# Reordering of the prologue across PE, ACT and DVE: first-batch attention, w3 magnitude sums and ternary weight preparation

A Trainium2 kernel in raw Bass, reviewed for correctness before it was run.

## The reference

~~~python
import numpy as np
import jax
import jax.numpy as jnp
def _softmax(x, axis=-1):
    return jax.nn.softmax(x, axis=axis)
def _gelu(x):
    return jax.nn.gelu(x, approximate=True)
def _silu(x):
    return jax.nn.silu(x)
def _sigmoid(x):
    return jax.nn.sigmoid(x)
def _layernorm(x, axis=-1, eps=1e-05):
    m = jnp.mean(x, axis=axis, keepdims=True)
    v = jnp.var(x, axis=axis, keepdims=True)
    return (x - m) / jnp.sqrt(v + eps)
def _scatter_add(tgt, idx, src, axis=0):
    return tgt.at[idx].add(src)
def _segment_sum(src, seg, n):
    return jax.ops.segment_sum(src, seg, n)
kernel_name = 'mk_seq_preln_d1_jaxref_r8_f9bb3d'
def setup_inputs(seed: int=0):
    np.random.seed(seed)
    _w = jnp.asarray
    def _L0_attn_setup():
        import jax, jax.numpy as jnp
        import numpy as np
        B, T, D, W = (2, 1024, 256, 128)
        PAD = -1.0
        key = jax.random.key(seed)
        k1, k2, k3 = jax.random.split(key, 3)
        x = jax.random.normal(k1, (B, T, D), jnp.float32)
        w_attn = jax.random.normal(k2, (3 * D, D), jnp.float32) * 0.02
        w_o = jax.random.normal(k3, (D, D), jnp.float32) * 0.02
        return {'x': x, 'w_attn': w_attn, 'w_o': w_o}
    _L0_attn_in = _L0_attn_setup()
    def _L0_ffn_setup():
        import jax, jax.numpy as jnp
        import numpy as np
        EPS = 1e-08
        def _quantize(w):
            gamma = jnp.mean(jnp.abs(w))
            return jnp.clip(jnp.round(w / (gamma + EPS)), -1.0, 1.0)
        def _bitlinear(x, w):
            return jnp.matmul(x, _quantize(w).T)
        key = jax.random.key(seed)
        k1, k2, k3, k4 = jax.random.split(key, 4)
        d, h = (256, 704)
        x = jax.random.normal(k1, (4, 256, d), dtype=jnp.float32)
        w1 = jax.random.normal(k2, (h, d), dtype=jnp.float32)
        w2 = jax.random.normal(k3, (h, d), dtype=jnp.float32)
        w3 = jax.random.normal(k4, (d, h), dtype=jnp.float32)
        return {'x': x, 'w1': w1, 'w2': w2, 'w3': w3}
    _L0_ffn_in = _L0_ffn_setup()
    _d = {'L0_attn_x': _L0_attn_in['x'], 'L0_attn_w_attn': _L0_attn_in['w_attn'], 'L0_attn_w_o': _L0_attn_in['w_o'], 'L0_ffn_w1': _L0_ffn_in['w1'], 'L0_ffn_w2': _L0_ffn_in['w2'], 'L0_ffn_w3': _L0_ffn_in['w3']}
    _x0 = _d['L0_attn_x']
    _d['L0_attn_x'] = jax.random.normal(jax.random.fold_in(jax.random.key(seed), 1), (8, 512, 256), dtype=_x0.dtype)
    del _x0
    return _d
def reference(L0_attn_x, L0_attn_w_attn, L0_attn_w_o, L0_ffn_w1, L0_ffn_w2, L0_ffn_w3):
    def _L0_attn_ref(x, w_attn, w_o):
        import jax, jax.numpy as jnp
        import numpy as np
        B, T, D, W = (2, 1024, 256, 128)
        PAD = -1.0
        Bn, Tn, Dn = x.shape
        w = Tn // W
        qkv = x @ w_attn.T
        q, k, v = jnp.split(qkv, 3, axis=-1)
        q = q / W
        bq = q.reshape(Bn, w, W, Dn)
        bk = k.reshape(Bn, w, W, Dn)
        bv = v.reshape(Bn, w, W, Dn)
        pad_blk = jnp.full((Bn, 1, W, Dn), PAD, dtype=x.dtype)
        bk_prev = jnp.concatenate([pad_blk, bk[:, :-1]], axis=1)
        bv_prev = jnp.concatenate([pad_blk, bv[:, :-1]], axis=1)
        bk2 = jnp.concatenate([bk_prev, bk], axis=2)
        bv2 = jnp.concatenate([bv_prev, bv], axis=2)
        t = jnp.arange(Tn, dtype=jnp.int32).reshape(w, W)
        t_prev = jnp.concatenate([jnp.full((1, W), -1, jnp.int32), t[:-1]], axis=0)
        tj = jnp.concatenate([t_prev, t], axis=1)
        ti = t[:, :, None]
        tjb = tj[:, None, :]
        keep = (ti >= tjb) & (ti <= tjb + W) & (tjb != -1)
        sim = jnp.einsum('bwie,bwje->bwij', bq, bk2)
        sim = jnp.where(keep[None], sim, 0.0)
        attn = jnp.square(jax.nn.relu(sim))
        out = jnp.einsum('bwij,bwje->bwie', attn, bv2)
        out = out.reshape(Bn, Tn, Dn)
        return out @ w_o.T
    def _L0_ffn_ref(x, w1, w2, w3):
        import jax, jax.numpy as jnp
        import numpy as np
        EPS = 1e-08
        def _quantize(w):
            gamma = jnp.mean(jnp.abs(w))
            return jnp.clip(jnp.round(w / (gamma + EPS)), -1.0, 1.0)
        def _bitlinear(x, w):
            return jnp.matmul(x, _quantize(w).T)
        x1 = _bitlinear(x, w1)
        x2 = _bitlinear(x, w2)
        hidden = jax.nn.sigmoid(x1) * x2
        return _bitlinear(hidden, w3)
    x = L0_attn_x
    x = x + _L0_attn_ref(_layernorm(x, axis=-1), L0_attn_w_attn, L0_attn_w_o)
    x = x + _L0_ffn_ref(_layernorm(x, axis=-1), L0_ffn_w1, L0_ffn_w2, L0_ffn_w3)
    return x
_drawn_inputs = setup_inputs
def setup_inputs(seed=0):
    import zlib
    import numpy as np
    out = dict(_drawn_inputs(seed))
    spreads = {}
    factors = {'L0_attn_w_attn': 8.0, 'L0_attn_w_o': 8.0}
    for name, (base, spread) in spreads.items():
        noise = np.random.default_rng([zlib.crc32(name.encode()), seed]).standard_normal(out[name].shape)
        drawn = base * np.exp(spread * noise) if base else spread * noise
        out[name] = jnp.asarray(drawn.astype(out[name].dtype))
    for name, factor in factors.items():
        out[name] = (out[name] * factor).astype(out[name].dtype)
    return out
~~~

## The kernel before

This version passed the check below.

Parts that the change does not touch are left out, as marked.

~~~python
from contextlib import ExitStack
import concourse.bass as bass
from concourse import mybir
P = 128
F32 = mybir.dt.float32
F32R = mybir.dt.float32r
BF16 = mybir.dt.bfloat16
ALU = mybir.AluOpType
ACT = mybir.ActivationFunctionType
AX_X = mybir.AxisListType.X
LN_EPS = 1e-5
QUANT_EPS = 1e-8
BIG = 3.4028234663852886e38
ZT, UV, SC, YA, XT, X2T = range(6)
A_USES = 12
FIRST_TURNS = {(0, XT): 0, (0, ZT): 2, (0, UV): 4, (1, XT): 6, (0, SC): 8, (1, ZT): 10, (0, YA): 12, (1, UV): 14,
               (0, X2T): 16}
FIRST_HIGHS = {(0, XT): 0, (0, ZT): 2, (0, UV): 4, (1, XT): 6, (1, ZT): 8, (1, UV): 10, (0, X2T): 12}
def turn_of(b, stage, last):
    if isinstance(b, int) and (b, stage) in FIRST_TURNS:
        return FIRST_TURNS[b, stage]
    if stage == XT:
# ... lines 23 to 34 left out
def build(nc, x, w_attn, w_o, w1, w2, w3, out):
    B, T, D = x.shape
    H = w1.shape[0]
    NB = T // P
    KD = D // P
    HC = H // P
    TAIL = H - HC * P
    assert NB == 4 and KD == 2 and TAIL == 64 and T == 512
    XB = NB * D
    NCH = 2 * HC + 1
    NU = HC + 1
    PS = 2
    WINDOW = float(P)
    x_dram = x.rearrange("b (j p) d -> p b j d", p=P)
    out_dram = out.rearrange("b (j p) d -> p b j d", p=P)
    with ExitStack() as ctx:
        def sb(name, shape, dt=F32):
            return ctx.enter_context(nc.sbuf_tensor(name, shape, dt))
        def bank(name):
            return ctx.enter_context(nc.psum_tensor(name, [P, 512], F32))
        def sem(name):
            return ctx.enter_context(nc.semaphore(name))
# ... lines 57 to 59 left out
        woT = sb("woT", [P, KD, D])
        w12_n = sb("w12_n", [P, NCH, D])
        w3_n = sb("w3_n", [P, KD, H])
        m_hi, m_lo = sb("m_hi", [P, KD, D], F32R), sb("m_lo", [P, KD, D], F32R)
        wvo_hi, wvo_lo = sb("wvo_hi", [P, KD, D], F32R), sb("wvo_lo", [P, KD, D], F32R)
        above12, below12 = sb("above12", [P, NCH, D], BF16), sb("below12", [P, NCH, D], BF16)
        H3 = (HC + 1) * P
        above3, below3 = sb("above3", [P, KD, H3], BF16), sb("below3", [P, KD, H3], BF16)
# ... lines 68 to 70 left out
        abs_total = sb("abs_total", [P, 3])
        thr, nthr = sb("thr", [P, 4]), sb("nthr", [P, 4])
        ident = sb("ident", [P, P])
        ident_bf, nident_bf = sb("ident_bf", [P, P], BF16), sb("nident_bf", [P, P], BF16)
# ... lines 75 to 130 left out
        N_FILLS = len(FILLS12) + KD * (HC + 1) // 4
        FILL_BANKS = [up_bank[0][0], up_bank[0][1], up_bank[1][0], up_bank[1][1], up_bank[0][0], up_bank[1][0],
# ... lines 133 to 136 left out
        def ternary_blocks(n):
            lo, hi = fill_range(n)
            if n < len(FILLS12):
                return [(above12[:, c, k * P:(k + 1) * P], below12[:, c, k * P:(k + 1) * P])
                        for k, c in (divmod(i, NCH) for i in range(lo, hi))]
            return [(above3[:, k, c * P:(c + 1) * P], below3[:, k, c * P:(c + 1) * P])
# ... lines 143 to 158 left out
        def _(sp):
            sp.dma_start(xblk(0, 0, 2).rearrange("p (j d) -> p j d", j=2), x_dram[:, 0, 0:2]).then_inc(x0_half_loaded, 16)
            sp.dma_start(wat[:, 0:2 * KD, :], w_attn[0:2 * D, :].rearrange("(c p) d -> p c d", p=P)).then_inc(wat_loaded, 16)
            sp.wait_ge(x_loaded, 16)
            sp.dma_start(w12_n[:, 0:HC, :], w1[0:HC * P, :].rearrange("(c p) d -> p c d", p=P)).then_inc(w1_loaded, 16)
            sp.dma_start(w12_n[TAIL:P, 2 * HC, :], w1[HC * P:H, :]).then_inc(w1_loaded, 16)
            sp.dma_start(xblk(1, 0, NB).rearrange("p (j d) -> p j d", j=NB), x_dram[:, 1]).then_inc(x_loaded, 16)
            sp.dma_start(w12_n[:, HC:2 * HC, :], w2[0:HC * P, :].rearrange("(c p) d -> p c d", p=P)).then_inc(w2_loaded, 16)
            sp.dma_start(w12_n[0:TAIL, 2 * HC, :], w2[HC * P:H, :]).then_inc(w2_loaded, 16)
            sp.dma_start(w3_n[:, :, :], w3.rearrange("(c p) h -> p c h", p=P)).then_inc(w3_loaded, 16)
            with sp.Fori(2, B) as i:
# ... lines 170 to 184 left out
        def _(pe):
# ... lines 186 to 243 left out
            AT = {(0, 0): (0, 0), (0, 1): (0, P), (1, 1): (0, 2 * P), (1, 2): (0, 3 * P),
                  (3, 3): (1, P), (2, 2): (1, 2 * P), (2, 3): (1, 3 * P)}
            def attend(b):
                for h in range(2):
                    bk = a_take(b, YA, h, need=UV)
                    pe.wait_ge(at_lo_ready, b * 2 + h + 1)
                    for i in (2 * h, 2 * h + 1):
                        terms = []
                        for j in ([i - 1] if i else []) + [i]:
                            g, c = AT[(j, i)]
                            terms.append((at_hi[:, g, c:c + P], at_lo[:, g, c:c + P], u_hi[:, j, :], u_lo[:, j, :]))
                        last = three(bk[:, (i % 2) * D:(i % 2 + 1) * D], terms)
                    last.then_inc(a_full, 1)
            def up(b, n):
                if isinstance(b, int) and b == 0 and n in (0, 1):
                    pe.wait_ge(prep_drained, len(FILLS12) - (n == 0))
                if n == 0:
                    pe.wait_ge(a_drained, turn_of(b, X2T, B - 1) + 2)
                if not (isinstance(b, int) and b == 0 and n < 2):
                    pe.wait_ge(hid_ready, b * NU + n - 1)
                chunks = [n, HC + n] if n < HC else [2 * HC]
                for g, c in enumerate(chunks):
                    at = 0
                    for k in range(KD):
                        for part in (x2T_hi, x2T_lo):
                            last = pe.matmul(up_bank[n % 2][g][:, :], w12T[:, k, c, :], part[:, k, :],
                                             start=(at == 0), stop=(at == 2 * KD - 1))
                            at += 1
                last.then_inc(up_full, 1)
            def down(b, n, tokens=range(NB)):
                if isinstance(b, int) and b == B - 1 and n >= NU - 2:
                    pe.wait_ge(hid_lo_last, n - (NU - 2) + 1)
                else:
                    pe.wait_ge(hid_lo_ready, b * NU + n + 1)
                if n == HC:
                    pe.wait_ge(hid_hi_ready, b * (NU + 1) + NU + 1)
                for j in tokens:
                    if n == 0 and j % 2 == 0 and not (isinstance(b, int) and b == 0):
                        pe.wait_ge(out_ready, b * 2 + j // 2 - 1)
                    js = slice(j * P, (j + 1) * P)
                    parts = [hid_hi[:, n, js], hid_lo[:, n, js]] if n < HC else [tail_st[:, js]]
                    for q, part in enumerate(parts):
                        last = pe.matmul(d_bank[j // 2][:, (j % 2) * D:(j % 2 + 1) * D], part, w3T[:, n, :],
                                         start=(n == 0 and j % 2 == 0 and q == 0), stop=(n == NU - 1 and q == len(parts) - 1),
                                         skip_group_check=True)
                    if n == NU - 1 and j % 2 == 1:
                        last.then_inc(d_full, 1)
            def turn_ternary(ns):
                for n in ns:
                    before = [m for m in range(n) if FILL_BANKS[m] is FILL_BANKS[n]]
                    if before:
                        pe.wait_ge(prep_drained, before[-1] + 1)
                    for q, (hi, lo) in enumerate(ternary_blocks(n)):
                        o = FILL_BANKS[n][:, q * P:(q + 1) * P]
                        pe.matmul(o, hi, ident_bf[:, :], start=True, stop=False)
                        last = pe.matmul(o, lo, nident_bf[:, :], start=False, stop=True)
                    last.then_inc(prep_full, 1)
            def compose(bk, lhs, rhs):
                for k in range(KD):
                    for c in range(KD):
                        last = pe.matmul(bk[:, k * D:(k + 1) * D], lhs(c)[:, k * P:(k + 1) * P], rhs(c),
                                         start=(c == 0), stop=(c == KD - 1))
                last.then_inc(comp_full, 1)
            def abs_sum(w):
                c0, c1 = w * PS, (w + 1) * PS
                pe.wait_ge(part_ready, c1)
                pe.matmul(d_bank[1][:, c0:c1], ones[:, :], abs_part[:, c0:c1], start=True, stop=True).then_inc(comp_full, 1)
            pe.wait_ge(zeroed, 3)
            for _ in range(10):
                pe.matmul(up_bank[0][0][:, 0:P], ones[:, :], ones[:, :], start=True, stop=True)
            pe.wait_ge(wat_loaded, 16)
            compose(d_bank[0], lambda c: wat[:, c, :], lambda c: wat[:, KD + c, :])
            pe.wait_ge(consts_ready, 1)
            pe.wait_ge(wo_loaded, 16)
            for e in range(KD):
                for c in range(KD):
                    last = pe.transpose(d_bank[1][:, e * D + c * P:e * D + (c + 1) * P], wo_n[:, c, e * P:(e + 1) * P],
                                        ident[:, :])
            last.then_inc(comp_full, 1)
            turn(0, XT, xn1, xn1_ready)
            pe.wait_ge(wo_turned, 1)
            pe.wait_ge(wv_loaded, 16)
            pe.wait_ge(comp_done, 1)
            compose(d_bank[0], lambda c: wat[:, 2 * KD + c, :], lambda c: woT[:, c, :])
            z_products(0)
            abs_sum(0)
            pe.wait_ge(comp_done, 2)
            u_products(0)
            turn(1, XT, xn1, xn1_ready)
            abs_sum(1)
            scores(0)
            z_products(1)
            pe.wait_ge(consts_ready, 3)
            pe.wait_ge(ternary_ready, 2)
            turn_ternary((0, 1))
            attend(0)
            abs_sum(2)
            u_products(1)
            pe.wait_ge(ternary_ready, 4)
            turn_ternary((2,))
            pe.wait_ge(total_ready, 3)
            turn(0, X2T, xn2, xn2_ready)
            pe.wait_ge(tails_ready, 2)
            turn_ternary(range(3, len(FILLS12)))
            def step(a, f, ahead, begun=False):
                if not begun:
                    z_products(a)
                up(f, 0)
                if not begun:
                    u_products(a)
                if begun:
                    pe.wait_ge(ternary_ready, 6)
                    pe.wait_ge(below3_ready, 2)
                    turn_ternary((len(FILLS12), len(FILLS12) + 1))
                up(f, 1)
                if begun:
                    turn_ternary((len(FILLS12) + 2,))
                up(f, 2)
                scores(a)
                up(f, 3)
                up(f, 4)
                attend(a)
                if begun:
                    pe.wait_ge(prep_drained, N_FILLS)
                down(f, 0)
                up(f, 5)
                if ahead:
                    turn(a + 1, XT, xn1, xn1_ready)
                down(f, 1)
                down(f, 2)
                down(f, 3)
                if ahead:
                    down(f, 4, (0,))
                    turn(a, X2T, xn2, xn2_ready, (0,))
                    down(f, 4, (1, 2))
                    turn(a, X2T, xn2, xn2_ready, (1,))
                    down(f, 4, (3,))
                else:
                    turn(a, X2T, xn2, xn2_ready, (0,))
                    turn(a, X2T, xn2, xn2_ready, (1,))
                    down(f, 4)
                down(f, 5)
            step(1, 0, True, begun=True)
            with pe.Fori(2, B - 1) as i:
                step(i, i - 1, True)
            step(B - 1, B - 2, False)
            last = B - 1
            for n in (0, 1, 2):
                up(last, n)
            down(last, 0)
            for n in (3, 4, 5):
                up(last, n)
            down(last, 1)
            down(last, 2)
            for tokens in ((0, 1), (2, 3)):
                for n in (3, 4, 5):
                    down(last, n, tokens)
        @block.scalar
        def _(act):
            def high_pair(b, stage, dst, halves=range(2)):
                for h in halves:
                    act.wait_ge(a_full, turn_of(b, stage, B - 1) + h + 1)
                    act.activation(dst(h), bank_of(b, stage, h)[:, :], ACT.Copy).then_inc(a_hi, 1)
            def x_high(b):
                high_pair(b, XT, lambda k: xT_of(b)[0][:, k, :])
            def z_high(b):
                high_pair(b, ZT, lambda m: z_hi[:, m, :])
            def u_high(b, halves=range(2)):
                high_pair(b, UV, lambda h: u_hi[:, 2 * h:2 * h + 2, :].rearrange("p j d -> p (j d)"), halves)
            def x2_high(b):
                high_pair(b, X2T, lambda k: x2T_hi[:, k, :])
            def squares(b, h):
                cols = slice(0, 512) if h == 0 else slice(P, 512)
                act.wait_ge(a_drained, turn_of(b, SC, B - 1) + h + 1)
                if not (isinstance(b, int) and b == 0):
                    act.wait_ge(at_lo_ready, b * 2 + h - 1)
                act.activation(sc_sq[:, h, cols], sc_pos[:, h, cols], ACT.Square, scale=1.0 / WINDOW).then_inc(sq_ready, 1)
                act.activation(at_hi[:, h, cols], sc_pos[:, h, cols], ACT.Square, scale=1.0 / WINDOW).then_inc(at_hi_ready, 1)
            def gates(b, n):
                act.wait_ge(up_full, b * NU + n + 1)
                if not (isinstance(b, int) and b == 0 and n < 2):
                    act.wait_ge(hid_ready, b * NU + n - 1)
                if n < HC:
                    g = act.activation(gate[:, n % 2, :], up_bank[n % 2][0][:, :], ACT.Sigmoid)
                else:
                    g = act.activation(gate[0:TAIL, n % 2, :], up_bank[n % 2][0][TAIL:P, :], ACT.Sigmoid)
                g.then_inc(gate_ready, 1)
            def hid_high(b, n):
                act.wait_ge(hid_ready, b * NU + n + 1)
                if n < HC:
                    act.activation(hid_hi[:, n, :], hid[:, n % 2, :], ACT.Copy).then_inc(hid_hi_ready, 1)
                else:
                    act.activation(tail_hi[0:TAIL, :], hid[0:TAIL, n % 2, :], ACT.Copy).then_inc(hid_hi_ready, 1)
            def tail_stack(b):
                act.activation(tail_st[TAIL:P, :], hid[0:TAIL, HC % 2, :], ACT.Copy).then_inc(hid_hi_ready, 1)
            def drain_ternary(ns):
                for n in ns:
                    act.wait_ge(prep_full, n + 1)
                    lo, hi = fill_range(n)
                    dst = w12T[:, :, :, :].rearrange("p k c q -> p (k c q)") if n < len(FILLS12) else \
                        w3T[:, :, :].rearrange("p c d -> p (c d)")
                    act.activation(dst[:, lo * P:hi * P], FILL_BANKS[n][:, 0:(hi - lo) * P], ACT.Copy)\
                       .then_inc(prep_drained, 1)
            def abs_sums(col, c, n, rows):
                act.activation(above12[rows, c:c + n, :].rearrange("p c d -> p (c d)"),
                               w12_n[rows, c:c + n, :].rearrange("p c d -> p (c d)"), ACT.Abs,
                               accum_out=abs_part[rows, col:col + 1]).then_inc(part_ready, 1)
            act.dma_start(xblk(0, 2, 2).rearrange("p (j d) -> p j d", j=2), x_dram[:, 0, 2:4]).then_inc(x_loaded, 16)
            act.dma_start(wo_n[:, :, :], w_o.rearrange("(c p) d -> p c d", p=P)).then_inc(wo_loaded, 16)
            act.dma_start(wat[:, 2 * KD:3 * KD, :], w_attn[2 * D:3 * D, :].rearrange("(c p) d -> p c d", p=P))\
               .then_inc(wv_loaded, 16)
            act.wait_ge(comp_full, 1)
            act.activation(m_hi[:, :, :].rearrange("p k d -> p (k d)"), d_bank[0][:, :], ACT.Copy).then_inc(comp_hi, 1)
            act.wait_ge(comp_full, 2)
            act.activation(woT[:, :, :].rearrange("p k d -> p (k d)"), d_bank[1][:, :], ACT.Copy).then_inc(wo_turned, 1)
            x_high(0)
            act.wait_ge(part_zeroed, 1)
            act.wait_ge(w1_loaded, 32)
            abs_sums(0, 0, HC, slice(0, P))
            act.wait_ge(comp_full, 3)
            act.activation(wvo_hi[:, :, :].rearrange("p k d -> p (k d)"), d_bank[0][:, :], ACT.Copy).then_inc(comp_hi, 1)
            abs_sums(1, 2 * HC, 1, slice(TAIL, P))
            z_high(0)
            act.wait_ge(w2_loaded, 32)
            abs_sums(PS, HC, HC, slice(0, P))
            u_high(0, (0,))
            abs_sums(PS + 1, 2 * HC, 1, slice(0, TAIL))
            u_high(0, (1,))
            x_high(1)
            squares(0, 0)
            squares(0, 1)
            z_high(1)
            drain_ternary((0, 1))
            act.wait_ge(w3_loaded, 16)
            for k in range(KD):
                act.activation(above3[:, k, 0:H], w3_n[:, k, :], ACT.Abs, accum_out=abs_part[:, 2 * PS + k:2 * PS + k + 1])\
                   .then_inc(part_ready, 1)
            u_high(1)
            drain_ternary((2,))
            x2_high(0)
            drain_ternary(range(3, len(FILLS12)))
            def step(a, f, ahead, begun=False):
                if not begun:
                    z_high(a)
                gates(f, 0)
                if not begun:
                    u_high(a, (0,))
                hid_high(f, 0)
                if not begun:
                    u_high(a, (1,))
                if begun:
                    drain_ternary((len(FILLS12), len(FILLS12) + 1))
                for n in (1, 2):
                    gates(f, n)
                    hid_high(f, n)
                    if begun and n == 1:
                        drain_ternary((len(FILLS12) + 2,))
                squares(a, 0)
                squares(a, 1)
                for n in (3, 4):
                    gates(f, n)
                    hid_high(f, n)
                gates(f, 5)
                if ahead:
                    x_high(a + 1)
                hid_high(f, 5)
                tail_stack(f)
                x2_high(a)
            step(1, 0, True, begun=True)
            with act.Fori(2, B - 1) as i:
                step(i, i - 1, True)
            step(B - 1, B - 2, False)
            last = B - 1
            for n in range(NU - 1):
                gates(last, n)
                if n < NU - 2:
                    hid_high(last, n)
            gates(last, NU - 1)
            hid_high(last, NU - 2)
            hid_high(last, NU - 1)
            tail_stack(last)
        @block.vector
        def _(dve):
            def block_stats(b, stats, stats_done, blocks=range(NB)):
                for j in blocks:
                    dve.bn_stats(stats[:, j, :], xblk(b, j)).then_inc(stats_done, 1)
            def moments(b, stats, stats_done, mv, mv_ready, blocks=range(NB)):
                wait_alone(dve, stats_done, b * NB + blocks[-1] + 1)
                for j in blocks:
                    dve.bn_aggr(mv[:, j, :], stats[:, j, :]).then_inc(mv_ready, 1)
            def normalise(b, mv, rstd, rstd_ready, piece, xn, xn_ready, blocks=range(NB)):
                dve.wait_ge(rstd_ready, piece)
                for j in blocks:
                    dve.tensor_scalar(xn[:, j, :], xblk(b, j), mv[:, j, 0:1], rstd[:, j:j + 1],
                                      ALU.subtract, ALU.mult).then_inc(xn_ready, 1)
            def low(b, stage, h, hi, dst):
                dve.wait_ge(a_hi, highs_of(b, stage, B - 1) + h + 1)
                dve.tensor_tensor(dst, bank_of(b, stage, h)[:, :], hi.bitcast(F32), ALU.subtract).then_inc(a_drained, 1)
            def x_low(b):
                for k in range(KD):
                    low(b, XT, k, xT_of(b)[0][:, k, :], xT_of(b)[1][:, k, :])
            def z_low(b, chunks=range(KD)):
                for m in chunks:
                    low(b, ZT, m, z_hi[:, m, :], z_lo[:, m, :])
            def u_low(b, halves=range(2)):
                for h in halves:
                    hs = slice(2 * h, 2 * h + 2)
                    low(b, UV, h, u_hi[:, hs, :].rearrange("p j d -> p (j d)"),
                        u_lo[:, hs, :].rearrange("p j d -> p (j d)"))
            def x2_low(b):
                for k in range(KD):
                    low(b, X2T, k, x2T_hi[:, k, :], x2T_lo[:, k, :])
            def mask(b, h):
                dve.wait_ge(a_full, turn_of(b, SC, B - 1) + h + 1)
                if not (isinstance(b, int) and b == 0):
                    dve.wait_ge(at_hi_ready, b * 2 + h - 1)
                cap = cap01[:, :, :, :].rearrange("p a c q -> p (a c q)") if h == 0 else \
                    cap23[:, :, :].rearrange("p a q -> p (a q)")
                cols = slice(0, 512) if h == 0 else slice(P, 512)
                dve.scalar_tensor_tensor(out=sc_pos[:, h, cols], in0=a_bank[h][:, cols], scalar=0.0, in1=cap,
                                         op0=ALU.max, op1=ALU.min).then_inc(a_drained, 1)
            def add_attention(b):
                for h in range(2):
                    dve.wait_ge(a_full, turn_of(b, YA, B - 1) + h + 1)
                    dve.tensor_tensor(xblk(b, 2 * h, 2), a_bank[h][:, :], xblk(b, 2 * h, 2), ALU.add).then_inc(a_drained, 1)
                    if h == 1:
                        moments(b, stats2, stats2_done, mv2, mv2_ready, (0, 1))
                    wait_alone(dve, a_drained, turn_of(b, YA, B - 1) + h + 1)
                    block_stats(b, stats2, stats2_done, (2 * h, 2 * h + 1))
                moments(b, stats2, stats2_done, mv2, mv2_ready, (2, 3))
            def hidden(b, n):
                dve.wait_ge(gate_ready, b * NU + n + 1)
                if not (isinstance(b, int) and b == 0 and n < 2):
                    dve.wait_ge(hid_lo_ready, b * NU + n - 1)
                if n == HC % 2 and not (isinstance(b, int) and b == 0):
                    dve.wait_ge(hid_hi_ready, b * (NU + 1))
                rows = slice(0, P) if n < HC else slice(0, TAIL)
                dve.tensor_tensor(hid[rows, n % 2, :], up_bank[n % 2][1 if n < HC else 0][rows, :], gate[rows, n % 2, :],
                                  ALU.mult).then_inc(hid_ready, 1)
            def add_ffn(b):
                for h in range(2):
                    dve.wait_ge(d_full, b * 2 + h + 1)
                    dve.tensor_tensor(xblk(b, 2 * h, 2), d_bank[h][:, :], xblk(b, 2 * h, 2), ALU.add).then_inc(out_ready, 1)
            dve.memset(abs_part[:, :], 0.0).then_inc(part_zeroed, 1)
            for h, loaded in enumerate((x0_half_loaded, x_loaded)):
                dve.wait_ge(loaded, 16)
                block_stats(0, stats1, stats1_done, (2 * h, 2 * h + 1))
                moments(0, stats1, stats1_done, mv1, mv1_ready, (2 * h, 2 * h + 1))
            for h in range(2):
                normalise(0, mv1, rstd1, rstd1_ready, h + 1, xn1, xn1_ready, (2 * h, 2 * h + 1))
            dve.wait_ge(comp_hi, 1)
            dve.tensor_tensor(m_lo[:, :, :].rearrange("p k d -> p (k d)"), d_bank[0][:, :],
                              m_hi[:, :, :].rearrange("p k d -> p (k d)").bitcast(F32), ALU.subtract).then_inc(comp_done, 1)
            x_low(0)
            dve.wait_ge(x_loaded, 32)
            block_stats(1, stats1, stats1_done)
            moments(1, stats1, stats1_done, mv1, mv1_ready)
            dve.wait_ge(comp_hi, 2)
            dve.tensor_tensor(wvo_lo[:, :, :].rearrange("p k d -> p (k d)"), d_bank[0][:, :],
                              wvo_hi[:, :, :].rearrange("p k d -> p (k d)").bitcast(F32), ALU.subtract).then_inc(comp_done, 1)
            def thresholds(w, tail_rows=None):
                dve.wait_ge(comp_full, 4 + w)
                dve.tensor_reduce(abs_total[:, w:w + 1], d_bank[1][:, w * PS:(w + 1) * PS], AX_X, ALU.add)\
                   .then_inc(total_ready, 1)
                dve.wait_ge(total_ready, w + 1)
                half_mean, half_eps = 0.5 / (H * D), 0.5 * QUANT_EPS
                for t, sign in ((thr, 1.0), (nthr, -1.0)):
                    for rows, c in [(slice(0, P), w)] + ([(tail_rows, 3)] if tail_rows else []):
                        dve.tensor_scalar(t[rows, c:c + 1], abs_total[rows, w:w + 1], sign * half_mean, sign * half_eps,
                                          ALU.mult, ALU.add).then_inc(thr_ready, 1)
            def compare(out, src, t, c, op):
                dve.tensor_scalar(out, src, t[:, c:c + 1], None, op).then_inc(ternary_ready, 1)
            z_low(0, (0,))
            thresholds(0, slice(TAIL, P))
            z_low(0, (1,))
            normalise(1, mv1, rstd1, rstd1_ready, 3, xn1, xn1_ready)
            u_low(0, (0,))
            dve.wait_ge(thr_ready, 4)
            compare(above12[:, 0:HC, :], w12_n[:, 0:HC, :], thr, 0, ALU.is_gt)
            u_low(0, (1,))
            x_low(1)
            dve.wait_ge(caps_ready, 4)
            mask(0, 0)
            thresholds(1, slice(0, TAIL))
            mask(0, 1)
            compare(below12[:, 0:HC, :], w12_n[:, 0:HC, :], nthr, 0, ALU.is_lt)
            dve.wait_ge(thr_ready, 8)
            compare(above12[:, HC:2 * HC, :], w12_n[:, HC:2 * HC, :], thr, 1, ALU.is_gt)
            z_low(1, (0,))
            compare(below12[:, HC:2 * HC, :], w12_n[:, HC:2 * HC, :], nthr, 1, ALU.is_lt)
            z_low(1, (1,))
            add_attention(0)
            thresholds(2)
            normalise(0, mv2, rstd2, rstd2_ready, 1, xn2, xn2_ready, (0, 1))
            normalise(0, mv2, rstd2, rstd2_ready, 2, xn2, xn2_ready, (2, 3))
            u_low(1)
            x2_low(0)
            dve.wait_ge(thr_ready, 10)
            compare(above3[:, :, 0:H], w3_n[:, :, :], thr, 2, ALU.is_gt)
            compare(above3[:, :, H:H3], w3_n[:, :, HC * P:H], thr, 2, ALU.is_gt)
            def step(a, f, ahead, begun=False):
                if not begun:
                    z_low(a)
                hidden(f, 0)
                if ahead:
                    wait_alone(dve, x_loaded, 16 * a + 32)
                    block_stats(a + 1, stats1, stats1_done)
                    moments(a + 1, stats1, stats1_done, mv1, mv1_ready)
                if not begun:
                    u_low(a)
                hidden(f, 1)
                if ahead:
                    normalise(a + 1, mv1, rstd1, rstd1_ready, a + 3, xn1, xn1_ready)
                hidden(f, 2)
                mask(a, 0)
                mask(a, 1)
                hidden(f, 3)
                hidden(f, 4)
                add_attention(a)
                normalise(a, mv2, rstd2, rstd2_ready, a * 2 + 1, xn2, xn2_ready, (0, 1))
                hidden(f, 5)
                normalise(a, mv2, rstd2, rstd2_ready, a * 2 + 2, xn2, xn2_ready, (2, 3))
                if ahead:
                    x_low(a + 1)
                x2_low(a)
                add_ffn(f)
            step(1, 0, True, begun=True)
            with dve.Fori(2, B - 1) as i:
                step(i, i - 1, True)
            step(B - 1, B - 2, False)
            last = B - 1
            for n in range(NU):
                hidden(last, n)
            for n in (NU - 2, NU - 1):
                dve.wait_ge(hid_hi_ready, last * (NU + 1) + n + 1)
                o, i, h = low_of(n)
                dve.tensor_tensor(o, i, h.bitcast(F32), ALU.subtract).then_inc(hid_lo_last, 1)
            add_ffn(last)
        @block.gpsimd
        def _(pool):
            def inv_std(piece, mv, mv_ready, count, veps, veps_ready, rstd, rstd_ready, blocks=slice(0, NB)):
                wait_alone(pool, mv_ready, count)
                pool.tensor_scalar(veps[:, blocks], mv[:, blocks, 1], LN_EPS, None, ALU.add).then_inc(veps_ready, 1)
                pool.wait_ge(veps_ready, piece + 1)
                pool.tensor_tensor(rstd[:, blocks], veps[:, blocks], neg_half[:, blocks], ALU.pow).then_inc(rstd_ready, 1)
            def inv_std1(b):
                inv_std(b + 1, mv1, mv1_ready, (b + 1) * NB, veps1, veps1_ready, rstd1, rstd1_ready)
            def inv_std2(b):
                for h in range(2):
                    inv_std(b * 2 + h, mv2, mv2_ready, b * NB + 2 * h + 2, veps2, veps2_ready, rstd2, rstd2_ready,
                            slice(2 * h, 2 * h + 2))
            def hid_low(b, n):
                pool.wait_ge(hid_hi_ready, b * (NU + 1) + n + 1)
                o, i, h = low_of(n)
                pool.tensor_tensor(o, i, h.bitcast(F32), ALU.subtract).then_inc(hid_lo_ready, 1)
            def at_low(b):
                for h in range(2):
                    cols = slice(0, 512) if h == 0 else slice(P, 512)
                    pool.wait_ge(sq_ready, b * 2 + h + 1)
                    pool.wait_ge(at_hi_ready, b * 2 + h + 1)
                    pool.tensor_tensor(at_lo[:, h, cols], sc_sq[:, h, cols], at_hi[:, h, cols].bitcast(F32),
                                       ALU.subtract).then_inc(at_lo_ready, 1)
            pool.memset(ident[:, :], 0.0).then_inc(zeroed, 1)
            pool.memset(neg_half[:, :], -0.5).then_inc(zeroed, 1)
            pool.memset(ones[:, :], 1.0).then_inc(zeroed, 1)
            pool.wait_ge(zeroed, 3)
            pool.affine_select(out=ident[:, :], in_=ident[:, :], compare_op=ALU.not_equal, fill=1.0, base=0,
                               pattern=[[-1, P]], channel_multiplier=1).then_inc(consts_ready, 1)
            for h in range(2):
                inv_std(h, mv1, mv1_ready, 2 * h + 2, veps1, veps1_ready, rstd1, rstd1_ready, slice(2 * h, 2 * h + 2))
            pool.memset(cap01[:, :, :, :], BIG).then_inc(zeroed, 1)
            pool.memset(cap23[:, :, :], BIG).then_inc(zeroed, 1)
            pool.wait_ge(zeroed, 5)
            same = dict(compare_op=ALU.is_ge, fill=0.0, base=0, channel_multiplier=-1)
            before = dict(compare_op=ALU.is_ge, fill=0.0, base=0, channel_multiplier=1)
            pool.affine_select(out=cap01[:, :, 0, :], in_=cap01[:, :, 0, :], pattern=[[0, 2], [1, P]], **same).then_inc(caps_ready, 1)
            pool.affine_select(out=cap01[:, :, 1, :], in_=cap01[:, :, 1, :], pattern=[[0, 2], [-1, P]], **before).then_inc(caps_ready, 1)
            pool.affine_select(out=cap23[:, 0:2, :], in_=cap23[:, 0:2, :], pattern=[[0, 2], [1, P]], **same).then_inc(caps_ready, 1)
# ... lines 722 to 727 left out
            pool.wait_ge(thr_ready, 8)
            for t, out, op in ((thr, above12, ALU.is_gt), (nthr, below12, ALU.is_lt)):
                pool.tensor_scalar(out[:, 2 * HC, :], w12_n[:, 2 * HC, :], t[:, 3:4], None, op).then_inc(tails_ready, 1)
            inv_std2(0)
            pool.wait_ge(w3_loaded, 16)
            pool.wait_ge(thr_ready, 10)
            pool.tensor_scalar(below3[:, :, H:H3], w3_n[:, :, HC * P:H], nthr[:, 2:3], None, ALU.is_lt)\
                .then_inc(below3_ready, 1)
            pool.tensor_scalar(below3[:, :, 0:H], w3_n[:, :, :], nthr[:, 2:3], None, ALU.is_lt).then_inc(below3_ready, 1)
            def step(a, f, ahead):
                hid_low(f, 0)
# ... lines 739 to 753 left out
_INS = ['L0_attn_x', 'L0_attn_w_attn', 'L0_attn_w_o', 'L0_ffn_w1', 'L0_ffn_w2', 'L0_ffn_w3']
def kernel(**inputs):
# ... lines 756 to 761 left out
    for name in _INS:
        a = _np.ascontiguousarray(inputs[name])
        arrays[f"in_{name}_dram"] = a
        args.append(nc.dram_tensor(f"in_{name}_dram", a.shape, _mybir.dt.from_np(a.dtype), kind="ExternalInput").ap())
    shape = inputs['L0_attn_x'].shape
    args.append(nc.dram_tensor("out_0_dram", shape, _mybir.dt.float32, kind="ExternalOutput").ap())
# ... lines 768 to 771 left out
~~~

## The change

The change brings the first batch's attention output and the w3 absolute-value sum forward in the prologue, ahead of the first two ternary weight transposes. PE now runs `attend(0)` and `abs_sum(2)` straight after `z_products(1)`. ACT computes the w3 sums before it drains fills 0 and 1. DVE runs `add_attention(0)` before the last w2 comparison, so the residual, the second layernorm and the w3 threshold can start sooner while weight preparation fills the gaps.

~~~diff
--- before.py
+++ after.py
@@ -332,13 +332,13 @@
             turn(1, XT, xn1, xn1_ready)
             abs_sum(1)
             scores(0)
             z_products(1)
+            attend(0)
+            abs_sum(2)
             pe.wait_ge(consts_ready, 3)
             pe.wait_ge(ternary_ready, 2)
             turn_ternary((0, 1))
-            attend(0)
-            abs_sum(2)
             u_products(1)
             pe.wait_ge(ternary_ready, 4)
             turn_ternary((2,))
             pe.wait_ge(total_ready, 3)
@@ -472,13 +472,13 @@
             x_high(1)
             squares(0, 0)
             squares(0, 1)
             z_high(1)
-            drain_ternary((0, 1))
             act.wait_ge(w3_loaded, 16)
             for k in range(KD):
                 act.activation(above3[:, k, 0:H], w3_n[:, k, :], ACT.Abs, accum_out=abs_part[:, 2 * PS + k:2 * PS + k + 1])\
                    .then_inc(part_ready, 1)
+            drain_ternary((0, 1))
             u_high(1)
             drain_ternary((2,))
             x2_high(0)
             drain_ternary(range(3, len(FILLS12)))
@@ -629,11 +629,11 @@
             compare(below12[:, 0:HC, :], w12_n[:, 0:HC, :], nthr, 0, ALU.is_lt)
             dve.wait_ge(thr_ready, 8)
             compare(above12[:, HC:2 * HC, :], w12_n[:, HC:2 * HC, :], thr, 1, ALU.is_gt)
             z_low(1, (0,))
-            compare(below12[:, HC:2 * HC, :], w12_n[:, HC:2 * HC, :], nthr, 1, ALU.is_lt)
             z_low(1, (1,))
             add_attention(0)
+            compare(below12[:, HC:2 * HC, :], w12_n[:, HC:2 * HC, :], nthr, 1, ALU.is_lt)
             thresholds(2)
             normalise(0, mv2, rstd2, rstd2_ready, 1, xn2, xn2_ready, (0, 1))
             normalise(0, mv2, rstd2, rstd2_ready, 2, xn2, xn2_ready, (2, 3))
             u_low(1)
~~~

## The check

The check is the build for the chip, then a run in the instruction-level simulator with its race detector on. The run must end, and the outputs must be finite and agree with the reference within bounds. The ways it can end:

A. it passes
B. a data race: two accesses to the same memory (SBUF, PSUM or DRAM) that nothing orders, a PSUM bank conflict among them
C. a semaphore race: a wait that different increments can meet, or an increment or clear that is not ordered with a wait and can change what the wait sees
D. deadlock or hang: instructions wait on each other for ever, whether the build finds the cycle, the simulator stops, or the run times out
E. NaN or inf turns up in an output or on the way
F. wrong values: finite, but they differ from the reference by more than the check allows
G. a read of memory that was never written or still holds another tile's data, or an access out of bounds
H. the build refuses the kernel: no space, an operand or instruction that the hardware rules do not allow, or a check of the builder such as low-precision accumulation
I. the chip stops the program with an error

## The review, before the run

The risk in a pure reordering is a wait that silently protected something else, or a new cycle between the in-order engines.

**Least trusted place: `d_bank[1]`.** `abs_sum(2)` makes PE write columns 4:6 of this bank, and `thresholds(1)` makes DVE read columns 2:4 of it. Different columns do not help, because the PSUM page of the Trainium skill says that two engines collide on a bank and quadrant whatever the address.
- Before, `pe.wait_ge(ternary_ready, 2)` stood ahead of `abs_sum(2)`. The second comparison follows `thresholds(1)` on DVE, so that wait ordered the pair. It now comes later.
- The replacement chain is in `attend(0)`, which waits `at_lo_ready` up to 2. Pool raises that after `sq_ready` 2. ACT raises `sq_ready` 2 only after `a_drained` reaches `turn_of(0, SC)` + 2 = 10.
- Count 10 is `mask(0, 1)`: x_low(0) gives 2, z_low(0) 4, u_low(0) 6, x_low(1) 8 and the masks 9 and 10. DVE issues `thresholds(1)` before `mask(0, 1)`, and it waits on its own `total_ready` in between. The read is therefore finished.

**A banks.** PE order is still ZT(1) at turn 10, YA(0) at 12, UV(1) at 14 and X2T(0) at 16, matching `FIRST_TURNS`.
- The body of `a_take` is not shown. The old `ternary_ready` 2 preceded `z_low(1)`, so it never protected the reuse of these banks. `a_take` already had to do that.
- `a_drained` and `a_hi` keep their order on DVE and ACT.

**Ternary counts.** `ternary_ready` is raised by DVE alone, and the comparisons keep their relative order. Count 4 is still `below12[:, HC:2 * HC, :]`.
- Fills 0 and 1 wait for 2 as before. The old version guaranteed no more at that point, so they need no w2 data.
- Fill 2 still waits for 4, and the later fills still wait for `tails_ready` 2.
- The moved comparison stays after `dve.wait_ge(thr_ready, 8)`, and nothing reads its output sooner.

**Identity constants.** `consts_ready` 3 still precedes every use of `ident_bf` and `nident_bf`. `attend` and `abs_sum` use neither.

**w3 sums.** `part_ready` is four from w1 and w2, then two from w3, which makes the 6 that `abs_sum(2)` needs. ACT alone raises it. The Abs output in `above3` is overwritten by DVE only after `thr_ready` 10, which follows `comp_full` 6 and so `part_ready` 6. `comp_full` keeps its order on PE.

**Deadlock trace.**
- ACT finishes `z_high(1)`, needs only `w3_loaded`, and raises `part_ready` to 6 before it waits on `prep_full`. Leaving `drain_ternary((0, 1))` first would have closed a cycle with PE; it was moved too.
- PE's `attend(0)` needs `z_low(1)` and `at_low(0)`, neither of which needs a ternary fill. `abs_sum(2)` then runs, followed by fills 0 and 1, which need only count 2.
- DVE's `add_attention(0)` needs `a_full` 13 and 14 from `attend(0)`. It then raises ternary count 4, and `thresholds(2)` finds `comp_full` 6 coming without any dependence on that count.
- ACT drains fills 0 and 1, then `u_high(1)` waits for `u_products(1)`, which follows them on PE. Fill 2 needs count 4, raised before `thresholds(2)`.
- Pool's `inv_std2(0)` needs `thr_ready` 8 and `mv2_ready`, both reachable. `turn(0, X2T, ...)` needs `xn2_ready`, also reachable.

**Operand reuse.** `u_high(1)` overwrites `u_hi` only after `a_full` 15, which PE raises after `attend(0)`. `z_high(1)` likewise follows `scores(0)`.

**Fill banks.** Fills 0 and 1 use `up_bank[0]`, touched earlier only by PE's warm-up matmuls. Reused banks wait on `prep_drained`.

**Numerics, shapes, loops.** The arithmetic and operands are identical, and the steady loop is untouched.

Chances: A 93%, B 3%, C 1%, D 2%, E 0%, F 0.5%, G 0.3%, H 0.2%, I 0%.

Forecast: A

## The result

The version passed the check.

## An earlier try

An earlier version of this change deadlocked:

~~~text
DeadlockException: Deadlock detected!
simulate(): machine quiescent with 36 timeline(s) still parked — deadlock:
  core 0 I-1257: parked on SemWait { wait: SyncWait { sync_type: semaphore, id: 122, ant_name: Some("prep_full"), wait_mode: sem_ge_imm, wait_value: Some(1), wait_reg: None }, receive_overhead_ns: 8 }
  core 0 I-1259: parked on DeviceAcquire { device: Engine { engine: Activation, component: WAIT_STAGE }, role: OTHER, parts: DeviceParts { mask: 65535, mode: 0 } }
  core 0 I-1261: parked on DeviceAcquire { device: Engine { engine: Activation, component: WAIT_STAGE }, role: OTHER, parts: DeviceParts { mask: 65535, mode: 0 } }
  core 0 I-1262: parked on DeviceAcquire { device: Engine { engine: Activation, component: WAIT_STAGE }, role: OTHER, parts: DeviceParts { mask: 65535, mode: 0 } }
  core 0 I-1264: parked on DeviceAcquire { device: Engine { engine: Activation, component: WAIT_STAGE }, role: OTHER, parts: DeviceParts { mask: 65535, mode: 0 } }
  core 0 I-1266: parked on DeviceAcquire { device: Engine { engine: Activation, component: WAIT_STAGE }, role: OTHER, parts: DeviceParts { mask: 65535, mode: 0 } }
[cut]
~~~

From that version to this one:

~~~diff
--- before.py
+++ after.py
@@ -467,23 +467,23 @@
             act.wait_ge(w2_loaded, 32)
             abs_sums(PS, HC, HC, slice(0, P))
             u_high(0, (0,))
             abs_sums(PS + 1, 2 * HC, 1, slice(0, TAIL))
             u_high(0, (1,))
             x_high(1)
             squares(0, 0)
             squares(0, 1)
             z_high(1)
-            drain_ternary((0, 1))
             act.wait_ge(w3_loaded, 16)
             for k in range(KD):
                 act.activation(above3[:, k, 0:H], w3_n[:, k, :], ACT.Abs, accum_out=abs_part[:, 2 * PS + k:2 * PS + k + 1])\
                    .then_inc(part_ready, 1)
+            drain_ternary((0, 1))
             u_high(1)
             drain_ternary((2,))
             x2_high(0)
             drain_ternary(range(3, len(FILLS12)))
             def step(a, f, ahead, begun=False):
                 if not begun:
                     z_high(a)
                 gates(f, 0)
                 if not begun:
@@ -624,21 +624,21 @@
             x_low(1)
             dve.wait_ge(caps_ready, 4)
             mask(0, 0)
             thresholds(1, slice(0, TAIL))
             mask(0, 1)
             compare(below12[:, 0:HC, :], w12_n[:, 0:HC, :], nthr, 0, ALU.is_lt)
             dve.wait_ge(thr_ready, 8)
             compare(above12[:, HC:2 * HC, :], w12_n[:, HC:2 * HC, :], thr, 1, ALU.is_gt)
             z_low(1, (0,))
-            compare(below12[:, HC:2 * HC, :], w12_n[:, HC:2 * HC, :], nthr, 1, ALU.is_lt)
             z_low(1, (1,))
             add_attention(0)
+            compare(below12[:, HC:2 * HC, :], w12_n[:, HC:2 * HC, :], nthr, 1, ALU.is_lt)
             thresholds(2)
             normalise(0, mv2, rstd2, rstd2_ready, 1, xn2, xn2_ready, (0, 1))
             normalise(0, mv2, rstd2, rstd2_ready, 2, xn2, xn2_ready, (2, 3))
             u_low(1)
             x2_low(0)
             dve.wait_ge(thr_ready, 10)
             compare(above3[:, :, 0:H], w3_n[:, :, :], thr, 2, ALU.is_gt)
             compare(above3[:, :, H:H3], w3_n[:, :, HC * P:H], thr, 2, ALU.is_gt)
             def step(a, f, ahead, begun=False):
~~~

## Which parts matter

Each of these was run through the same check:

- the change without its part at lines 336 to 336 (from `pe.wait_ge(consts_ready, 3)`) of the kernel before: deadlocked ("DeadlockException: Deadlock detected! / simulate(): machine quiescent with 53 timeline(s) still parked — deadlock: /   core 0 I-1237: parked on SemWait { wait: SyncWait { sync_type: semaphore, id: 134, ant_name: Some("a_full"), wait_mode: sem_ge_imm, wait_value: Some(15), wait_reg: None }, receive_overhead_ns: 8 }")
- the change without its part at lines 476 to 476 (from `drain_ternary((0, 1))`) of the kernel before: deadlocked ("DeadlockException: Deadlock detected! / simulate(): machine quiescent with 36 timeline(s) still parked — deadlock: /   core 0 I-1257: parked on SemWait { wait: SyncWait { sync_type: semaphore, id: 122, ant_name: Some("prep_full"), wait_mode: sem_ge_imm, wait_value: Some(1), wait_reg: None }, receive_overhead_ns: 8 }")
- the change without its part at lines 481 to 481 (from `u_high(1)`) of the kernel before: deadlocked ("DeadlockException: Deadlock detected! / simulate(): machine quiescent with 14 timeline(s) still parked — deadlock: /   core 0 I-1276: parked on SemWait { wait: SyncWait { sync_type: semaphore, id: 140, ant_name: Some("up_full"), wait_mode: sem_ge_imm, wait_value: Some(1), wait_reg: None }, receive_overhead_ns: 8 }")

## Why

**The two closest engines: PE and ACT.** On PE, the code order is now `attend(0)`, `abs_sum(2)`, then `turn_ternary((0, 1))`. `abs_sum(2)` runs `pe.wait_ge(part_ready, c1)` with c1 = 3 × 2 = 6. ACT raises `part_ready` four times for w1 and w2, and the two w3 `ACT.Abs` instructions bring it to 6.

On ACT, the passing version places those two instructions before `drain_ternary((0, 1))`. They wait only for `w3_loaded`, so PE gets its count, moves on to fills 0 and 1, and raises `prep_full` for the drains.

The earlier try kept `drain_ternary((0, 1))` ahead of the w3 sums. ACT then waited for `prep_full` 1. PE raises that in `turn_ternary((0, 1))`, which stands after `abs_sum(2)`. PE's `abs_sum(2)` needed `part_ready` 6, which ACT raises only after the drain. The printed park on `prep_full` with value 1 is ACT's side of this cycle. PE's side is read from the code, since the listing is cut.

The run that left the drain at line 476 as well as adding the later copy deadlocked with the same first parked wait. It had the DVE move in place, so moving the comparison does not cure the cycle; the ACT order does.

**The other two runs test missing work, not order.**
- Without the insertion at line 336, `attend(0)` and `abs_sum(2)` vanish from PE altogether. `a_full` loses two increments, so `u_high(1)`, which needs 14 + 0 + 1 = 15, can find at most 14, even if `u_products(1)` runs to its end.
- Without the insertion at line 481, fills 0 and 1 are never drained. `prep_drained` ends two short of `len(FILLS12)`, while `up(0, 0)` needs `len(FILLS12) - (n == 0)`, one short. PE never raises `up_full`, and ACT parks on `up_full` 1.

**The DVE move.** The comparison that raises `ternary_ready` to 4 now follows `add_attention(0)`, which waits for `a_full` 13 and 14. PE raises those in `attend(0)`, which stands before `pe.wait_ge(ternary_ready, 4)`, so no cycle forms. Had that wait stood ahead of `attend(0)` on PE, PE and DVE would have waited for each other (not run). The comparison's old place needs nothing from PE's moved work, so the move looks like scheduling rather than a repair. No run isolates it.

**`d_bank[1]`.** PE writes columns 4:6 in `abs_sum(2)`; DVE reads columns 2:4 in `thresholds(1)`. The wait on `ternary_ready` 2 used to stand between them on PE and now comes later. The order survives through `pe.wait_ge(at_lo_ready, b * 2 + h + 1)` in `attend(0)`. Its second pass needs Pool's `at_low`, which needs `squares(0, 1)`, which needs `a_drained` 10. That count comes from `mask(0, 1)`, issued on DVE after `thresholds(1)` has waited for its own `total_ready`. A second chain gives the same order without `attend(0)`: `abs_sum(2)` waits for `part_ready` 6, and on ACT the w3 sums that raise it follow `squares(0, 1)`, which has waited for `a_drained` 10.

**Counts that are position-coded.** `comp_full` still reaches 6 at `abs_sum(2)`, and the A-bank turns keep the order of `FIRST_TURNS`, because the moved work passes no other producer of those semaphores on its engine. The comparisons keep their relative order, so `ternary_ready` 2 and 4 mean what they meant.

**Not settled.** The bodies of `a_take` and `fill_range` are left out, so bank reuse and which blocks fills 0 and 1 read rest on the passing runs. Whether the new order is faster is not shown.

## On a chip

The pass shows ordering only under the simulator. The PSUM page of the Trainium skill says that the chip does not arbitrate when two engines touch one bank and quadrant at once and reports an error instead, so on a chip `d_bank[1]` rests on the semaphore chains through `at_lo_ready` and `part_ready`, which are read from the code. Any gain in time is supported by nothing shown.

## The review in hindsight

The forecast was right. The deciding step was the deadlock trace: "Leaving `drain_ternary((0, 1))` first would have closed a cycle with PE; it was moved too." The earlier try and the run that kept the drain at line 476 both stopped at exactly that point, on `prep_full` 1.

The review also looked for what replaced the wait on `ternary_ready` 2 as protection of `d_bank[1]`, and found the chain through `mask(0, 1)` and `a_drained` 10 with its numbers. The pass agrees with that chain, though no run removes it. The review did not name the second path: `abs_sum(2)`'s own wait for `part_ready` 6, which ACT raises after `squares(0, 1)`.

The trace treated the DVE move as safe because `attend(0)` stands before the wait for count 4 on PE. That holds in the code shown.

## What to carry to other kernels

When work moves earlier on one in-order engine, take each wait inside it, find the instruction that raises that count, and check that nothing ahead of it on its own engine waits, directly or through another engine, for work now placed later on the first engine. Here PE's new order needed a matching move on ACT, and without it the kernel deadlocked. When a wait ends up behind an instruction it used to precede, list the pairs it ordered by accident, by PSUM bank rather than by column, and find the chain that orders them now.
